# A change to a kernel

A Trainium2 kernel in Tile for eight cores. Each change is traced through the code before it is run; then its result is given, and at the end why.

## The inputs

From the reference program:

~~~python
kernel_name = 'mk_seq_postln_d1_jaxref_r4_dea2df'
~~~

The reference program's inputs, by name, type and shape, before any split over the cores:

~~~text
L0_attn_x: bfloat16 [4, 1024, 256]
L0_attn_norm1_w: bfloat16 [256]
L0_attn_Wx: bfloat16 [256, 256]
L0_attn_Wy: bfloat16 [256, 256]
L0_attn_conv_w: bfloat16 [4, 256]
L0_attn_conv_b: bfloat16 [256]
L0_attn_Wi: bfloat16 [256, 256]
L0_attn_Wa: bfloat16 [256, 256]
L0_attn_lam: bfloat16 [256]
L0_attn_Wo: bfloat16 [256, 256]
L0_attn_norm2_w: bfloat16 [256]
L0_attn_Wg: bfloat16 [256, 1024]
L0_attn_Wu: bfloat16 [256, 1024]
L0_attn_Wd: bfloat16 [1024, 256]
L0_ffn_W1: bfloat16 [256, 1024]
L0_ffn_b1: bfloat16 [1024]
L0_ffn_W2: bfloat16 [1024, 256]
L0_ffn_b2: bfloat16 [256]
~~~

## The kernel

This version passes the check below. Lines that stand in the diff are not repeated here, as marked.

~~~python
import concourse.bass as bass
import concourse.tile as tile
from concourse import mybir
from concourse.masks import make_identity
F32 = mybir.dt.float32
BF = mybir.dt.bfloat16
ALU = mybir.AluOpType
ACT = mybir.ActivationFunctionType
AX = mybir.AxisListType
# ... lines 10 to 15 stand in the diff
class K:
    pass
def kernel(tc, ins, outs):
    nc = tc.nc
    with (
        tc.tile_pool(name="cst", bufs=1) as cst,
# ... lines 22 to 79 stand in the diff
    ones1 = cst.tile([1, 128], BF, name="ones1")
# ... lines 81 to 222 stand in the diff
        V.tensor_copy(out=k.snd[:, 0:2], in_=hl[:, :, 255])
        inc = cc.remote_dma_broadcast_einops(recv[c][:], k.snd[:], remote_sem=cc.sems[c], repeat="R p f -> S p R f")
# ... lines 225 to 395 stand in the diff
~~~

## The check

Each version is built for the chip and then run in the instruction-level simulator with its race detector on. The run must end, and the outputs must be finite and agree with the reference within bounds. A version can fail by a data race, a semaphore race, a deadlock, NaN or inf, wrong values, a read of memory that it has not written, or a refusal by the build. The simulator fills memory that was never written with NaN and refuses most reads of bytes that still belong to an earlier tile. Tile gives a tile its slot at its first write; tiles of one tag take their slots in the order in which the code first writes them, while other ready work may be reordered; a deadlock over slots is found when the kernel is built.

## Change 1, to the kernel above

~~~diff
--- before.py
+++ after.py
@@ -10,6 +10,7 @@
 ENG = mybir.EngineType
 EPS_RMS = 1e-6
 EPS_LN = 1e-5
+NWARM = 9
 GROUPS = [list(range(8))]
 def input_shard_spec():
     return {"L0_attn_x": (("core_a", "core_b"), None, None)}
@@ -22,58 +23,67 @@
         tc.tile_pool(name="sb", bufs=2) as sb,
         tc.tile_pool(name="ps", bufs=1, space=bass.MemoryType.PSUM) as ps,
     ):
-        recv = [cst.tile([128, 8, 4], F32, name=f"recv{c}") for c in range(2)]
+        recv = [cst.tile([128, 8, 6], F32, name=f"recv{c}") for c in range(2)]
         outg = [cst.tile([128, 8, 256], BF, name=f"outg{t}") for t in range(4)]
         with tc.collective(
             replica_groups=GROUPS,
             shared_outs=[r[:] for r in recv] + [o[:] for o in outg],
             sems=6,
         ) as cc:
-            with tc.manual_schedule(engines={ENG.PE, ENG.Activation, ENG.Pool, ENG.SP}):
+            with tc.manual_schedule(engines={ENG.PE, ENG.Activation, ENG.Pool, ENG.SP, ENG.DVE}):
                 body(tc, nc, ins, outs, cst, sb, ps, cc, recv, outg)
 def body(tc, nc, ins, outs, cst, sb, ps, cc, recv, outg):
     V, S, G, T = nc.vector, nc.scalar, nc.gpsimd, nc.tensor
     out = outs[0]
     x = ins["L0_attn_x"]
+    xh = cst.tile([36, 2, 256], BF, name="xh")
+    V.memset(xh[:].bitcast(F32), 0.0)
     xall = cst.tile([128, 8, 256], BF, name="xall")
     xv = x[0].rearrange("(n p) d -> p n d", p=128)
     nc.sync.dma_start(out=xall[:, 0:4, :], in_=xv[:, 0:4, :])
-    vec = cst.tile([24, 128], BF, name="vec")
-    nc.scalar.dma_start(out=vec[4:6, :], in_=ins["L0_attn_lam"].rearrange("(k p) -> k p", p=128))
-    nc.scalar.dma_start(out=vec[0:2, :], in_=ins["L0_attn_norm1_w"].rearrange("(k p) -> k p", p=128))
-    G.dma_start(out=vec[8:16, :], in_=ins["L0_attn_conv_w"].rearrange("t (k p) -> (t k) p", p=128))
-    G.dma_start(out=vec[2:4, :], in_=ins["L0_attn_conv_b"].rearrange("(k p) -> k p", p=128))
-    G.dma_start(out=vec[6:8, :], in_=ins["L0_attn_norm2_w"].rearrange("(k p) -> k p", p=128))
-    G.dma_start(out=vec[16:24, :], in_=ins["L0_ffn_b1"].rearrange("(k p) -> k p", p=128))
-    b2row = cst.tile([1, 256], BF, name="b2row")
+    veca = cst.tile([16, 128], BF, name="veca")
+    vecb = cst.tile([10, 128], BF, name="vecb")
+    def load_vec(eng, t, r0, nm):
+        eng.dma_start(out=t, in_=ins[nm].rearrange("(k p) -> k p", p=128))
+    load_vec(nc.scalar, veca[0:2, :], 0, "L0_attn_norm1_w")
+    load_vec(nc.scalar, veca[4:6, :], 0, "L0_attn_lam")
+    load_vec(nc.scalar, veca[2:4, :], 0, "L0_attn_conv_b")
+    nc.sync.dma_start(out=veca[8:16, :], in_=ins["L0_attn_conv_w"].rearrange("t (k p) -> (t k) p", p=128))
+    G.dma_start(out=xh[32:36, :, :], in_=x[0].rearrange("(s r) d -> r s d", r=256)[252:256, 1:3, :])
+    G.dma_start(out=xh[0:4, 1, :], in_=x[0].rearrange("(s r) d -> s r d", r=256)[0, 252:256, :])
     W = {}
-    def load_w(key, name, eng):
+    def load_w(key, name):
         w = ins[name]
         t = cst.tile([128, w.shape[0] // 128, w.shape[1]], BF, name="w_" + key)
-        eng.dma_start(out=t[:], in_=w.rearrange("(k p) n -> p k n", p=128))
+        nc.sync.dma_start(out=t[:], in_=w.rearrange("(k p) n -> p k n", p=128))
         W[key] = t
-    xh = cst.tile([6, 2, 256], BF, name="xh")
-    load_w("x", "L0_attn_Wx", nc.sync)
-    xs_ = x[0].rearrange("(s r) d -> s r d", r=256)
-    nc.sync.dma_start(out=xh[3:6, :, :], in_=x[0].rearrange("(s r) d -> r s d", r=256)[253:256, 1:3, :])
-    nc.sync.dma_start(out=xh[0:3, 1, :], in_=xs_[0, 253:256, :])
-    load_w("a", "L0_attn_Wa", nc.sync)
-    load_w("i", "L0_attn_Wi", nc.sync)
-    load_w("y", "L0_attn_Wy", nc.sync)
+    load_w("x", "L0_attn_Wx")
     nc.sync.dma_start(out=xall[:, 4:8, :], in_=xv[:, 4:8, :])
-    load_w("o", "L0_attn_Wo", nc.sync)
-    load_w("g", "L0_attn_Wg", nc.sync)
-    load_w("u", "L0_attn_Wu", nc.sync)
-    load_w("d", "L0_attn_Wd", nc.sync)
-    load_w("1", "L0_ffn_W1", nc.sync)
-    load_w("2", "L0_ffn_W2", nc.sync)
+    load_w("y", "L0_attn_Wy")
+    load_w("a", "L0_attn_Wa")
+    load_w("i", "L0_attn_Wi")
+    load_w("o", "L0_attn_Wo")
+    load_w("g", "L0_attn_Wg")
+    load_w("u", "L0_attn_Wu")
+    load_vec(nc.sync, vecb[0:2, :], 0, "L0_attn_norm2_w")
+    load_vec(nc.sync, vecb[2:10, :], 0, "L0_ffn_b1")
+    b2row = cst.tile([1, 256], BF, name="b2row")
     nc.sync.dma_start(out=b2row[:], in_=ins["L0_ffn_b2"].rearrange("(o n) -> o n", o=1))
+    load_w("d", "L0_attn_Wd")
+    load_w("1", "L0_ffn_W1")
+    load_w("2", "L0_ffn_W2")
+    S.preload_act_table(ACT.Sqrt)
     pid = nc.partition_id()
     half = pid % 2
+    pair = pid // 2
     zero = cst.tile([128, 512], BF, name="zero")
-    V.memset(zero[:], 0.0)
+    V.memset(zero[:].bitcast(F32), 0.0)
     nhalf = cst.tile([128, 2], F32, name="nhalf")
     V.memset(nhalf[:], -0.5)
+    epsr = cst.tile([128, 1], F32, name="epsr")
+    V.memset(epsr[:], EPS_RMS)
+    ms1 = [cst.tile([128, 3], F32, name=f"ms1{c}") for c in range(2)]
+    V.memset(ms1[0][:], 1.0)
     hsel = cst.tile([128, 2], F32, name="hsel")
     V.memset(hsel[:, 0:1], 0.0)
     V.memset(hsel[:, 1:2], 1.0)
@@ -81,142 +91,155 @@
     V.memset(ones1[:], 1.0)
     ident = cst.tile([128, 128], BF, name="ident")
     make_identity(nc, ident[:])
-    G.memset(xh[0:3, 0, :], 0.0)
     hf = cst.tile([128, 1], F32, name="hf")
     V.tensor_copy(out=hf[:], in_=hsel[:, bass.ds(half, 1)])
-    def mm_tile(nm):
-        return ps.tile([128, 2, 256], F32, name=nm, tag="mm", bufs=4)
+    def mm_tile(nm, shape=(128, 2, 256)):
+        return ps.tile(list(shape), F32, name=nm, tag="mm", bufs=4)
     def tok_tile(nm):
         return ps.tile([128, 2, 256], F32, name=nm, tag="tok", bufs=2)
-    def tp_tile(nm):
-        return ps.tile([128, 2, 256], BF, name=nm, tag="tp", bufs=2)
-    warm = mm_tile("warm")
-    for i in range(9):
+    def tp_tile(nm, w=256):
+        return ps.tile([128, 2, w], BF, name=nm, tag="tp", bufs=2)
+    warm = tok_tile("warm")
+    for i in range(NWARM):
         T.matmul(warm[:].rearrange("p a b -> p (a b)"), lhsT=zero[:, 0:128], rhs=zero[:], start=True, stop=True)
-    vps = ps.tile([128, 24], BF, name="vps", tag="tp", bufs=2)
-    T.transpose(vps[:], vec[:], ident[0:24, 0:24])
-    vf = cst.tile([128, 24], F32, name="vf")
-    V.tensor_copy(out=vf[:], in_=vps[:])
-    n1w, cb, lam, n2w, b1 = vf[:, 0:2], vf[:, 2:4], vf[:, 4:6], vf[:, 6:8], vf[:, 16:24]
-    spl = cst.tile([128, 2], F32, name="spl")
-    S.activation(out=spl[:], in_=lam, func=ACT.Softplus)
-    sp4 = cst.tile([128, 2], F32, name="sp4")
-    V.tensor_scalar(out=sp4[:], in0=spl[:], scalar1=-4.0, scalar2=None, op0=ALU.mult)
-    sp4b = cst.tile([128, 2], F32, name="sp4b")
-    V.tensor_scalar(out=sp4b[:], in0=spl[:], scalar1=-1024.0, scalar2=None, op0=ALU.mult)
-    def rstd_of(ms, eps, shape, nm):
-        ve = sb.tile(shape, F32, name="ve" + nm)
-        r = sb.tile(shape, F32, name="rs" + nm)
-        G.tensor_scalar(out=ve[:], in0=ms, scalar1=eps, scalar2=None, op0=ALU.add)
-        G.tensor_tensor(out=r[:], in0=ve[:], in1=nhalf[0 : shape[0], 0 : shape[1]], op=ALU.pow)
-        return r
     C = [K(), K()]
-    def front_a(c):
-        k = C[c]
-        k.xt = [xall[:, bass.ds(half * 2 + (4 * c + n), 1), :].rearrange("p a b -> p (a b)") for n in range(2)]
-        ms = sb.tile([128, 2], F32, name="ms1")
+    for c in range(2):
+        C[c].xt = [xall[:, bass.ds(half * 2 + (4 * c + n), 1), :].rearrange("p a b -> p (a b)") for n in range(2)]
+    def stats(c):
+        k = C[c]
         junk = sb.tile([128, 2, 256], BF, name="junk")
+        junkh = sb.tile([36, 256], BF, name="junkh")
         V.tensor_tensor_reduce(out=junk[:, 0, :], in0=k.xt[0], in1=k.xt[0], scale=1.0 / 256, scalar=0.0,
-                               op0=ALU.mult, op1=ALU.add, accum_out=ms[:, 0:1])
-        S.activation(out=junk[:, 1, :], in_=k.xt[1], func=ACT.Square, scale=1.0 / 16, accum_out=ms[:, 1:2])
-        r = rstd_of(ms[:], EPS_RMS, [128, 2], "1")
-        xn = sb.tile([128, 2, 256], BF, name="xn")
-        tp = tp_tile("tp1")
-        for n in range(2):
-            V.tensor_scalar(out=xn[:, n, :], in0=k.xt[n], scalar1=r[:, n : n + 1], scalar2=None, op0=ALU.mult)
-        for n in range(2):
+                               op0=ALU.mult, op1=ALU.add, accum_out=ms1[c][:, 0:1])
+        S.activation(out=junk[:, 1, :], in_=k.xt[1], func=ACT.Square, scale=1.0 / 16, accum_out=ms1[c][:, 1:2])
+        if c == 0:
+            k.xhv = xh[:, bass.ds(half, 1), :].rearrange("p a b -> p (a b)")
+            V.tensor_tensor_reduce(out=junkh[:], in0=k.xhv, in1=k.xhv, scale=1.0 / 256, scalar=0.0,
+                                   op0=ALU.mult, op1=ALU.add, accum_out=ms1[c][0:36, 2:3])
+    xnh = cst.tile([36, 256], BF, name="xnh")
+    def rstd1(c):
+        k = C[c]
+        w = 3 - c
+        sd = sb.tile([128, 3], F32, name="sd")
+        S.activation(out=sd[:, 0:w], in_=ms1[c][:, 0:w], func=ACT.Sqrt, bias=epsr[:])
+        k.r1 = sb.tile([128, 3], F32, name="rs1")
+        V.reciprocal(out=k.r1[:, 0:w], in_=sd[:, 0:w])
+        k.xn = sb.tile([128, 2, 256], BF, name="xn")
+        for n in range(2):
+            V.tensor_scalar(out=k.xn[:, n, :], in0=k.xt[n], scalar1=k.r1[:, n : n + 1], scalar2=None, op0=ALU.mult)
+        if c == 0:
+            V.tensor_scalar(out=xnh[:], in0=k.xhv, scalar1=k.r1[0:36, 2:3], scalar2=None, op0=ALU.mult)
+    def tp1(c):
+        k = C[c]
+        k.tp = tp_tile("tp1", 260)
+        b = 32 * c
+        for kk in range(2):
+            fs = slice(kk * 128, kk * 128 + 128)
+            for n in range(2):
+                T.transpose(k.tp[:, kk, 4 + n * 128 : 4 + n * 128 + 128], k.xn[:, n, fs], ident[:])
+            T.transpose(k.tp[:, kk, 0:4], xnh[b : b + 4, fs], ident[b : b + 4, b : b + 4])
+    def vecs_a():
+        vps = ps.tile([128, 16], BF, name="vpsa", tag="tp", bufs=2)
+        T.transpose(vps[:], veca[:], ident[0:16, 0:16])
+        vf = cst.tile([128, 16], F32, name="vfa")
+        V.tensor_copy(out=vf[:], in_=vps[:])
+        return vf
+    def tT(c):
+        k = C[c]
+        k.tT = sb.tile([128, 2, 260], BF, name="tT")
+        V.tensor_scalar(out=k.tT[:, 0, 0:260], in0=k.tp[:, 0, :], scalar1=n1w[:, 0:1], scalar2=None, op0=ALU.mult)
+        if c == 0:
+            S.activation(out=k.tT[:, 1, :], in_=k.tp[:, 1, :], func=ACT.Copy, scale=n1w[:, 1:2])
+        else:
+            V.tensor_scalar(out=k.tT[:, 1, :], in0=k.tp[:, 1, :], scalar1=n1w[:, 1:2], scalar2=None, op0=ALU.mult)
+    def wx(c):
+        k = C[c]
+        k.xps = []
+        for e in range(2):
+            p = mm_tile("xps", (128, 260))
             for kk in range(2):
-                T.transpose(tp[:, kk, n * 128 : n * 128 + 128], xn[:, n, kk * 128 : kk * 128 + 128], ident[:])
-        k.tT = sb.tile([128, 2, 256], BF, name="tT")
-        V.tensor_scalar(out=k.tT[:, 0, :], in0=tp[:, 0, :], scalar1=n1w[:, 0:1], scalar2=None, op0=ALU.mult)
-        S.activation(out=k.tT[:, 1, :], in_=tp[:, 1, :], func=ACT.Copy, scale=n1w[:, 1:2])
-    def halo():
-        xhv = xh[:, bass.ds(half, 1), :].rearrange("p a b -> p (a b)")
-        ms = sb.tile([6, 1], F32, name="msh")
-        junk = sb.tile([6, 256], BF, name="junkh")
-        V.tensor_tensor_reduce(out=junk[:], in0=xhv, in1=xhv, scale=1.0 / 256, scalar=0.0,
-                               op0=ALU.mult, op1=ALU.add, accum_out=ms[:])
-        r = rstd_of(ms[:], EPS_RMS, [6, 1], "h")
-        xn = sb.tile([6, 256], BF, name="xnh")
-        V.tensor_scalar(out=xn[:], in0=xhv, scalar1=r[:], scalar2=None, op0=ALU.mult)
-        tp = ps.tile([128, 2, 8], BF, name="tph", tag="tp", bufs=2)
-        for kk in range(2):
-            T.transpose(tp[:, kk, 0:6], xn[:, kk * 128 : kk * 128 + 128], ident[0:6, 0:6])
-        tTh = sb.tile([128, 2, 6], BF, name="tTh")
-        for kk in range(2):
-            V.tensor_scalar(out=tTh[:, kk, :], in0=tp[:, kk, 0:6], scalar1=n1w[:, kk : kk + 1], scalar2=None, op0=ALU.mult)
-        xp = ps.tile([128, 2, 6], F32, name="xph", tag="tok", bufs=2)
-        for e in range(2):
-            for kk in range(2):
-                T.matmul(xp[:, e, :], lhsT=W["x"][:, kk, e * 128 : e * 128 + 128], rhs=tTh[:, kk, :], start=kk == 0, stop=kk == 1)
-        for c in range(2):
-            C[c].xb = cst.tile([128, 2, 259], BF, name=f"xb{c}")
-            V.tensor_copy(out=C[c].xb[:, :, 0:3], in_=xp[:, :, 3 * c : 3 * c + 3])
+                T.matmul(p[:], lhsT=W["x"][:, kk, e * 128 : e * 128 + 128], rhs=k.tT[:, kk, :], start=kk == 0, stop=kk == 1)
+            k.xps.append(p)
+    def xb(c):
+        k = C[c]
+        k.xb = sb.tile([128, 2, 260], BF, name="xb")
+        if c == 0:
+            S.activation(out=k.xb[:, 0, :], in_=k.xps[0][:], func=ACT.Copy)
+        else:
+            V.tensor_copy(out=k.xb[:, 0, :], in_=k.xps[0][:])
+        V.tensor_copy(out=k.xb[:, 1, :], in_=k.xps[1][:])
+    def conv(c):
+        k = C[c]
+        k.cps = mm_tile("cps")
+        for e in range(2):
+            for t in range(4):
+                T.matmul(k.cps[:, e, :], lhsT=dg[:, t * 2 + e, :], rhs=k.xb[:, e, t + 1 : t + 257], start=t == 0, stop=t == 3)
     def proj(w, rhs, nm):
         p = mm_tile(nm)
         for e in range(2):
             for kk in range(2):
-                T.matmul(p[:, e, :], lhsT=W[w][:, kk, e * 128 : e * 128 + 128], rhs=rhs[:, kk, :], start=kk == 0, stop=kk == 1)
+                T.matmul(p[:, e, :], lhsT=W[w][:, kk, e * 128 : e * 128 + 128], rhs=rhs(kk), start=kk == 0, stop=kk == 1)
         return p
-    def front_x(c):
-        k = C[c]
-        p = proj("x", k.tT, "xps")
-        S.activation(out=k.xb[:, :, 3:259], in_=p[:], func=ACT.Copy)
-    def front_conv(c):
-        k = C[c]
-        p = mm_tile("cps")
-        for e in range(2):
-            for t in range(4):
-                T.matmul(p[:, e, :], lhsT=dg[:, t * 2 + e, :], rhs=k.xb[:, e, t : t + 256], start=t == 0, stop=t == 3)
+    main = slice(4, 260)
+    def y_mm(c):
+        k = C[c]
+        k.yp = proj("y", lambda kk: k.tT[:, kk, main], "yp")
+    def xc_(c):
+        k = C[c]
         k.xc = sb.tile([128, 2, 256], BF, name="xc")
-        V.tensor_scalar(out=k.xc[:, 0, :], in0=p[:, 0, :], scalar1=cb[:, 0:1], scalar2=None, op0=ALU.add)
-        S.activation(out=k.xc[:, 1, :], in_=p[:, 1, :], func=ACT.Identity, bias=cb[:, 1:2])
+        for e in range(2):
+            if c == 0:
+                V.tensor_scalar(out=k.xc[:, e, :], in0=k.cps[:, e, :], scalar1=cb[:, e : e + 1], scalar2=None, op0=ALU.add)
+            else:
+                S.activation(out=k.xc[:, e, :], in_=k.cps[:, e, :], func=ACT.Identity, bias=cb[:, e : e + 1])
     def gates_mm(c):
         k = C[c]
-        k.zr = proj("a", k.xc, "zr")
-        k.zi = proj("i", k.xc, "zi")
-    def y_mm(c):
-        k = C[c]
-        yp = proj("y", k.tT, "yp")
+        k.zr = proj("a", lambda kk: k.xc[:, kk, :], "zr")
+        k.zi = proj("i", lambda kk: k.xc[:, kk, :], "zi")
+    def y_evac0():
+        k = C[0]
         k.y = sb.tile([128, 2, 256], BF, name="y")
-        S.activation(out=k.y[:], in_=yp[:], func=ACT.Copy)
+        V.tensor_copy(out=k.y[:], in_=k.yp[:])
         y2 = sb.tile([128, 2, 256], BF, name="y2")
         G.tensor_tensor(out=y2[:], in0=k.y[:], in1=k.y[:], op=ALU.mult)
         G.tensor_scalar(out=y2[:], in0=y2[:], scalar1=0.044715, scalar2=1.0, op0=ALU.mult, op1=ALU.add)
         k.q = sb.tile([128, 2, 256], BF, name="q")
         G.tensor_tensor(out=k.q[:], in0=y2[:], in1=k.y[:], op=ALU.mult)
-    def gates1(c):
-        k = C[c]
-        tr = sb.tile([128, 2, 256], F32, name="tr")
-        S.activation(out=tr[:], in_=k.zr[:], func=ACT.Tanh, scale=0.5)
-        ti = sb.tile([128, 2, 256], BF, name="ti")
-        S.activation(out=ti[:], in_=k.zi[:], func=ACT.Tanh, scale=0.5)
+    def act_gates(c):
+        k = C[c]
+        k.tr = sb.tile([128, 2, 256], F32, name="tr")
+        k.ti = sb.tile([128, 2, 256], BF, name="ti")
         k.a = sb.tile([128, 2, 256], F32, name="a")
-        for e in range(2):
-            S.activation(out=k.a[:, e, :], in_=tr[:, e, :], func=ACT.Exp, scale=sp4[:, e : e + 1], bias=sp4[:, e : e + 1])
-        sq = sb.tile([128, 2, 256], F32, name="sq")
-        S.activation(out=sq[:], in_=k.a[:], func=ACT.Square)
+        if c == 0:
+            S.activation(out=k.tr[:], in_=k.zr[:], func=ACT.Tanh, scale=0.5)
+        else:
+            sm = sb.tile([128, 2], F32, name="sm")
+            for e in range(2):
+                S.activation(out=k.tr[:, e, :], in_=k.zr[:, e, :], func=ACT.Tanh, scale=0.5, accum_out=sm[:, e : e + 1])
+        for e in range(2):
+            S.activation(out=k.a[:, e, :], in_=k.tr[:, e, :], func=ACT.Exp, scale=sp4[:, e : e + 1], bias=sp4[:, e : e + 1])
+        S.activation(out=k.ti[:], in_=k.zi[:], func=ACT.Tanh, scale=0.5)
+        if c == 1:
+            for e in range(2):
+                S.activation(out=k.snd[:, 4 + e : 5 + e], in_=sm[:, e : e + 1], func=ACT.Exp, scale=sp4[:, e : e + 1], bias=sp4b[:, e : e + 1])
+    def dve_m(c):
+        k = C[c]
         k.m = sb.tile([128, 2, 256], F32, name="m")
-        V.tensor_scalar(out=k.m[:], in0=sq[:], scalar1=1.0, scalar2=-1e-12, op0=ALU.subtract, op1=ALU.min)
+        for e in range(2):
+            V.scalar_tensor_tensor(out=k.m[:, e, :], in0=k.a[:, e, :], scalar=-1.0, in1=k.a[:, e, :], op0=ALU.mult, op1=ALU.mult)
+        V.tensor_scalar(out=k.m[:], in0=k.m[:], scalar1=1.0, scalar2=1e-12, op0=ALU.add, op1=ALU.max)
+    def dve_u(c):
+        k = C[c]
         k.u = sb.tile([128, 2, 256], BF, name="u")
-        V.scalar_tensor_tensor(out=k.u[:], in0=ti[:], scalar=1.0, in1=k.xc[:], op0=ALU.add, op1=ALU.mult)
-        sm = sb.tile([128, 2], F32, name="sm")
-        V.tensor_reduce(out=sm[:], in_=tr[:], axis=AX.X, op=ALU.add)
-        k.snd = cst.tile([128, 4], F32, name=f"snd{c}")
-        for e in range(2):
-            S.activation(out=k.snd[:, 2 + e : 3 + e], in_=sm[:, e : e + 1], func=ACT.Exp, scale=sp4[:, e : e + 1], bias=sp4b[:, e : e + 1])
-    def ygelu(c):
-        k = C[c]
-        th = sb.tile([128, 2, 256], BF, name="th")
-        S.activation(out=th[:], in_=k.q[:], func=ACT.Tanh, scale=0.7978845608028654)
-        k.w = sb.tile([128, 2, 256], BF, name="wy")
-        V.scalar_tensor_tensor(out=k.w[:], in0=th[:], scalar=1.0, in1=k.y[:], op0=ALU.add, op1=ALU.mult)
-    def gates2(c):
-        k = C[c]
-        s = sb.tile([128, 2, 256], BF, name="s")
-        S.activation(out=s[:], in_=k.m[:], func=ACT.Sqrt, scale=-0.25)
+        V.scalar_tensor_tensor(out=k.u[:], in0=k.ti[:], scalar=1.0, in1=k.xc[:], op0=ALU.add, op1=ALU.mult)
+    def act_sqrt(c):
+        k = C[c]
+        k.s = sb.tile([128, 2, 256], BF, name="s")
+        S.activation(out=k.s[:], in_=k.m[:], func=ACT.Sqrt, scale=0.25)
+    def bscan(c):
+        k = C[c]
         k.b = sb.tile([128, 2, 256], BF, name="b")
-        V.tensor_tensor(out=k.b[:], in0=s[:], in1=k.u[:], op=ALU.mult)
+        V.tensor_tensor(out=k.b[:], in0=k.s[:], in1=k.u[:], op=ALU.mult)
         hl = sb.tile([128, 2, 256], F32, name="hl")
         for e in range(2):
             V.tensor_tensor_scan(out=hl[:, e, :], data0=k.a[:, e, :], data1=k.b[:, e, :], initial=0.0, op0=ALU.mult, op1=ALU.add)
@@ -225,171 +248,254 @@
         cc.wait_inc(cc.sems[c], inc, acquire=[recv[c][:]])
     def carry(c):
         k = C[c]
-        pr = sb.tile([128, 2, 4], F32, name="pr")
-        V.tensor_copy(out=pr[:], in_=recv[c][:].rearrange("p (b h) f -> p b h f", h=2)[:, bass.ds(pid // 2, 1), :, :].rearrange("p a h f -> p (a h) f"))
-        LA, PA, LB, PB = pr[:, 0, 0:2], pr[:, 0, 2:4], pr[:, 1, 0:2], pr[:, 1, 2:4]
+        rv = recv[c][:].rearrange("p (b h) f -> p b (h f)", h=2)[:, bass.ds(pair, 1), :].rearrange("p a f -> p (a f)")
         k.carry = sb.tile([128, 2], F32, name="carry")
         if c == 0:
-            V.tensor_scalar(out=k.carry[:], in0=LA, scalar1=hf[:], scalar2=None, op0=ALU.mult)
-            k.cA = cst.tile([128, 2], F32, name="cA")
-            V.tensor_tensor(out=k.cA[:], in0=LA, in1=PB, op=ALU.mult)
-            V.tensor_tensor(out=k.cA[:], in0=k.cA[:], in1=LB, op=ALU.add)
+            V.tensor_scalar(out=k.carry[:], in0=rv[:, 0:2], scalar1=hf[:], scalar2=None, op0=ALU.mult)
         else:
-            cA = C[0].cA
+            pr = sb.tile([128, 12], F32, name="pr")
+            V.tensor_copy(out=pr[:], in_=rv)
+            LA, PA, HB = pr[:, 0:2], pr[:, 4:6], pr[:, 8:10]
             d = sb.tile([128, 2], F32, name="dcar")
-            V.tensor_tensor(out=d[:], in0=PA, in1=cA[:], op=ALU.mult)
+            V.tensor_tensor(out=d[:], in0=PA, in1=HB, op=ALU.mult)
             V.tensor_tensor(out=d[:], in0=d[:], in1=LA, op=ALU.add)
-            V.tensor_tensor(out=d[:], in0=d[:], in1=cA[:], op=ALU.subtract)
-            V.scalar_tensor_tensor(out=k.carry[:], in0=d[:], scalar=hf[:], in1=cA[:], op0=ALU.mult, op1=ALU.add)
-    def rescan(c):
-        k = C[c]
-        hs = sb.tile([128, 2, 256], F32, name="hs")
-        k.hy = sb.tile([128, 2, 256], BF, name="hy")
-        for n in range(2):
-            sl = slice(n * 128, n * 128 + 128)
-            for e in range(2):
-                init = k.carry[:, e : e + 1] if n == 0 else hs[:, e, 127:128]
-                V.tensor_tensor_scan(out=hs[:, e, sl], data0=k.a[:, e, sl], data1=k.b[:, e, sl], initial=init, op0=ALU.mult, op1=ALU.add)
-            V.scalar_tensor_tensor(out=k.hy[:, :, sl], in0=hs[:, :, sl], scalar=0.5, in1=k.w[:, :, sl], op0=ALU.mult, op1=ALU.mult)
-    def wo(c):
-        k = C[c]
-        p = tok_tile("wop")
-        ms = sb.tile([128, 2], F32, name="ms2")
-        k.r0 = sb.tile([128, 2, 256], F32, name="r0")
-        un = sb.tile([128, 2, 256], BF, name="un")
-        for n in range(2):
-            T.matmul(p[:, n, :], lhsT=ident[:], rhs=k.xt[n], start=True, stop=False)
-            for kk in range(2):
-                T.matmul(p[:, n, :], lhsT=k.hy[:, kk, n * 128 : n * 128 + 128], rhs=W["o"][:, kk, :], start=False, stop=kk == 1)
-        for n in range(2):
-            junk = sb.tile([128, 256], BF, name="junk2")
-            S.activation(out=junk[:], in_=p[:, n, :], func=ACT.Square, scale=1.0 / 16, accum_out=ms[:, n : n + 1])
-        r = rstd_of(ms[:], EPS_RMS, [128, 2], "2")
-        for n in range(2):
-            V.tensor_scalar(out=un[:, n, :], in0=p[:, n, :], scalar1=r[:, n : n + 1], scalar2=None, op0=ALU.mult)
-        for n in range(2):
-            V.tensor_tensor(out=k.r0[:, n, :], in0=p[:, n, :], in1=k.xt[n], op=ALU.add)
-        tp = tp_tile("tp2")
-        for n in range(2):
-            for kk in range(2):
-                T.transpose(tp[:, kk, n * 128 : n * 128 + 128], un[:, n, kk * 128 : kk * 128 + 128], ident[:])
+            V.tensor_tensor(out=d[:], in0=d[:], in1=HB, op=ALU.subtract)
+            V.scalar_tensor_tensor(out=k.carry[:], in0=d[:], scalar=hf[:], in1=HB, op0=ALU.mult, op1=ALU.add)
+    def th0():
+        k = C[0]
+        k.th = sb.tile([128, 2, 256], BF, name="th")
+        S.activation(out=k.th[:], in_=k.q[:], func=ACT.Tanh, scale=0.7978845608028654)
+    def w0():
+        k = C[0]
+        k.w = sb.tile([128, 2, 256], BF, name="wy")
+        V.scalar_tensor_tensor(out=k.w[:], in0=k.th[:], scalar=1.0, in1=k.y[:], op0=ALU.add, op1=ALU.mult)
+    def yg1():
+        k = C[1]
+        k.w = sb.tile([128, 2, 256], BF, name="wy")
+        S.activation(out=k.w[:], in_=k.yp[:], func=ACT.Gelu_apprx_tanh)
+    def rescan(c, n):
+        k = C[c]
+        if n == 0:
+            k.hs = sb.tile([128, 2, 256], F32, name="hs")
+            k.hy = sb.tile([128, 2, 256], BF, name="hy")
+        sl = slice(n * 128, n * 128 + 128)
+        for e in range(2):
+            init = k.carry[:, e : e + 1] if n == 0 else k.hs[:, e, 127:128]
+            V.tensor_tensor_scan(out=k.hs[:, e, sl], data0=k.a[:, e, sl], data1=k.b[:, e, sl], initial=init, op0=ALU.mult, op1=ALU.add)
+        if c == 0:
+            V.scalar_tensor_tensor(out=k.hy[:, :, sl], in0=k.hs[:, :, sl], scalar=0.5, in1=k.w[:, :, sl], op0=ALU.mult, op1=ALU.mult)
+        else:
+            V.tensor_tensor(out=k.hy[:, :, sl], in0=k.hs[:, :, sl], in1=k.w[:, :, sl], op=ALU.mult)
+    def hfin0():
+        V.tensor_copy(out=C[1].snd[:, 2:4], in_=C[0].hs[:, :, 255])
+    def rstd_of(ms, eps, w, nm):
+        ve = sb.tile([128, w], F32, name="ve" + nm)
+        r = sb.tile([128, w], F32, name="rs" + nm)
+        G.tensor_scalar(out=ve[:], in0=ms, scalar1=eps, scalar2=None, op0=ALU.add)
+        G.tensor_tensor(out=r[:], in0=ve[:], in1=nhalf[:, 0:w], op=ALU.pow)
+        return r
+    def wo(c, n):
+        k = C[c]
+        if n == 0:
+            k.h1 = tok_tile("h1")
+            k.ms2 = sb.tile([128, 2], F32, name="ms2")
+        p = k.h1
+        T.matmul(p[:, n, :], lhsT=ident[:], rhs=k.xt[n], start=True, stop=False)
+        for kk in range(2):
+            T.matmul(p[:, n, :], lhsT=k.hy[:, kk, n * 128 : n * 128 + 128], rhs=W["o"][:, kk, :], start=False, stop=kk == 1)
+        junk = sb.tile([128, 256], BF, name="junk2")
+        S.activation(out=junk[:], in_=p[:, n, :], func=ACT.Square, scale=1.0 / 16, accum_out=k.ms2[:, n : n + 1])
+    def un(c):
+        k = C[c]
+        r = rstd_of(k.ms2[:], EPS_RMS, 2, "2")
+        k.un = sb.tile([128, 2, 256], BF, name="un")
+        V.tensor_scalar(out=k.un[:, 0, :], in0=k.h1[:, 0, :], scalar1=r[:, 0:1], scalar2=None, op0=ALU.mult)
+        S.activation(out=k.un[:, 1, :], in_=k.h1[:, 1, :], func=ACT.Copy, scale=r[:, 1:2])
+    def uT(c):
+        k = C[c]
+        tp = tp_tile("tp2", 256)
+        for kk in range(2):
+            for n in range(2):
+                T.transpose(tp[:, kk, n * 128 : n * 128 + 128], k.un[:, n, kk * 128 : kk * 128 + 128], ident[:])
         k.uT = sb.tile([128, 2, 256], BF, name="uT")
         V.tensor_scalar(out=k.uT[:, 0, :], in0=tp[:, 0, :], scalar1=n2w[:, 0:1], scalar2=None, op0=ALU.mult)
         S.activation(out=k.uT[:, 1, :], in_=tp[:, 1, :], func=ACT.Copy, scale=n2w[:, 1:2])
-    def gu(c):
-        k = C[c]
-        k.act = sb.tile([128, 8, 256], BF, name="act")
-        for jj in range(4):
-            g = mm_tile("gp")
+    def gu(c, jj):
+        k = C[c]
+        if jj == 0:
+            k.act = sb.tile([128, 8, 256], BF, name="act")
+        g = mm_tile("gp")
+        u = mm_tile("up")
+        for wt, p in (("g", g), ("u", u)):
             for j in range(2):
                 J = (jj * 2 + j) * 128
                 for kk in range(2):
-                    T.matmul(g[:, j, :], lhsT=W["g"][:, kk, J : J + 128], rhs=k.uT[:, kk, :], start=kk == 0, stop=kk == 1)
-            u = mm_tile("up")
-            for j in range(2):
-                J = (jj * 2 + j) * 128
-                for kk in range(2):
-                    T.matmul(u[:, j, :], lhsT=W["u"][:, kk, J : J + 128], rhs=k.uT[:, kk, :], start=kk == 0, stop=kk == 1)
-            gg = sb.tile([128, 2, 256], BF, name="gg", bufs=3)
-            S.activation(out=gg[:], in_=g[:], func=ACT.Gelu_apprx_tanh)
-            V.tensor_tensor(out=k.act[:, jj * 2 : jj * 2 + 2, :], in0=u[:], in1=gg[:], op=ALU.mult)
+                    T.matmul(p[:, j, :], lhsT=W[wt][:, kk, J : J + 128], rhs=k.uT[:, kk, :], start=kk == 0, stop=kk == 1)
+        gg = sb.tile([128, 2, 256], BF, name="gg", bufs=3)
+        S.activation(out=gg[:], in_=g[:], func=ACT.Gelu_apprx_tanh)
+        V.tensor_tensor(out=k.act[:, jj * 2 : jj * 2 + 2, :], in0=u[:], in1=gg[:], op=ALU.mult)
+    def down(c):
+        k = C[c]
+        for n in range(2):
+            T.matmul(k.h1[:, n, :], lhsT=ident[:], rhs=k.xt[n], start=False, stop=False)
+            for j in range(8):
+                T.matmul(k.h1[:, n, :], lhsT=k.act[:, j, n * 128 : n * 128 + 128], rhs=W["d"][:, j, :], start=False, stop=j == 7)
     def ln_stats(src, n, mv):
         st = sb.tile([128, 6], F32, name="st")
         V.bn_stats(out=st[:], in_=src)
         V.bn_aggr(out=mv[:, n, :], in_=st[:])
-    def down(c):
-        k = C[c]
-        p = tok_tile("dp")
-        r1 = sb.tile([128, 2, 256], F32, name="r1")
+    def ln1(c):
+        k = C[c]
         mv = sb.tile([128, 2, 2], F32, name="mv")
         k.x1 = sb.tile([128, 2, 256], BF, name="x1")
         for n in range(2):
-            for j in range(8):
-                T.matmul(p[:, n, :], lhsT=k.act[:, j, n * 128 : n * 128 + 128], rhs=W["d"][:, j, :], start=j == 0, stop=j == 7)
-        for n in range(2):
-            V.tensor_tensor(out=r1[:, n, :], in0=p[:, n, :], in1=k.r0[:, n, :], op=ALU.add)
-            ln_stats(r1[:, n, :], n, mv)
-        r = rstd_of(mv[:, :, 1], EPS_LN, [128, 2], "3")
-        for n in range(2):
-            V.tensor_scalar(out=k.x1[:, n, :], in0=r1[:, n, :], scalar1=mv[:, n, 0:1], scalar2=r[:, n : n + 1], op0=ALU.subtract, op1=ALU.mult)
+            ln_stats(k.h1[:, n, :], n, mv)
+        r = rstd_of(mv[:, :, 1], EPS_LN, 2, "3")
+        for n in range(2):
+            V.tensor_scalar(out=k.x1[:, n, :], in0=k.h1[:, n, :], scalar1=mv[:, n, 0:1], scalar2=r[:, n : n + 1], op0=ALU.subtract, op1=ALU.mult)
     def x1T(c):
         k = C[c]
-        tp = tp_tile("tp3")
-        for n in range(2):
-            for kk in range(2):
+        tp = tp_tile("tp3", 256)
+        for kk in range(2):
+            for n in range(2):
                 T.transpose(tp[:, kk, n * 128 : n * 128 + 128], k.x1[:, n, kk * 128 : kk * 128 + 128], ident[:])
         k.x1T = sb.tile([128, 2, 256], BF, name="x1T")
-        V.tensor_copy(out=k.x1T[:], in_=tp[:])
-    def w1(c):
-        k = C[c]
-        k.h = sb.tile([128, 8, 256], BF, name="h")
-        for jj in range(4):
-            p = mm_tile("hp")
-            for j in range(2):
-                J = (jj * 2 + j) * 128
-                for kk in range(2):
-                    T.matmul(p[:, j, :], lhsT=W["1"][:, kk, J : J + 128], rhs=k.x1T[:, kk, :], start=kk == 0, stop=kk == 1)
-            a, b = jj * 2, jj * 2 + 1
-            S.activation(out=k.h[:, a, :], in_=p[:, 0, :], func=ACT.Relu, bias=b1[:, a : a + 1])
-            V.tensor_scalar(out=k.h[:, b, :], in0=p[:, 1, :], scalar1=b1[:, b : b + 1], scalar2=0.0, op0=ALU.add, op1=ALU.max)
+        V.tensor_copy(out=k.x1T[:, 0, :], in_=tp[:, 0, :])
+        S.activation(out=k.x1T[:, 1, :], in_=tp[:, 1, :], func=ACT.Copy)
+    def w1(c, jj):
+        k = C[c]
+        if jj == 0:
+            k.h = sb.tile([128, 8, 256], BF, name="h")
+        p = mm_tile("hp")
+        for j in range(2):
+            J = (jj * 2 + j) * 128
+            for kk in range(2):
+                T.matmul(p[:, j, :], lhsT=W["1"][:, kk, J : J + 128], rhs=k.x1T[:, kk, :], start=kk == 0, stop=kk == 1)
+        a, b = jj * 2, jj * 2 + 1
+        S.activation(out=k.h[:, a, :], in_=p[:, 0, :], func=ACT.Relu, bias=b1[:, a : a + 1])
+        V.tensor_scalar(out=k.h[:, b, :], in0=p[:, 1, :], scalar1=b1[:, b : b + 1], scalar2=0.0, op0=ALU.add, op1=ALU.max)
     def w2(c):
         k = C[c]
         p = tok_tile("op")
-        mv = sb.tile([128, 2, 2], F32, name="mv2")
+        k.op = p
         for n in range(2):
             T.matmul(p[:, n, :], lhsT=ident[:], rhs=k.x1[:, n, :], start=True, stop=False)
             T.matmul(p[:, n, :], lhsT=ones1[:], rhs=b2row[:], start=False, stop=False)
             for j in range(8):
                 T.matmul(p[:, n, :], lhsT=k.h[:, j, n * 128 : n * 128 + 128], rhs=W["2"][:, j, :], start=False, stop=j == 7)
+    def ln2(c):
+        k = C[c]
+        mv = sb.tile([128, 2, 2], F32, name="mv2")
+        rr = []
+        for n in range(2):
+            ln_stats(k.op[:, n, :], n, mv)
         for n in range(2):
             t = 2 * c + n
-            ln_stats(p[:, n, :], n, mv)
-            r = rstd_of(mv[:, n, 1:2], EPS_LN, [128, 1], "4")
-            o = sb.tile([128, 256], BF, name="o")
-            V.tensor_scalar(out=o[:], in0=p[:, n, :], scalar1=mv[:, n, 0:1], scalar2=r[:], op0=ALU.subtract, op1=ALU.mult)
+            r = rstd_of(mv[:, n, 1:2], EPS_LN, 1, "4")
+            o = sb.tile([128, 256], BF, name="o", bufs=4)
+            V.tensor_scalar(out=o[:], in0=k.op[:, n, :], scalar1=mv[:, n, 0:1], scalar2=r[:], op0=ALU.subtract, op1=ALU.mult)
             inc = cc.remote_dma_broadcast_einops(outg[t][:], o[:], remote_sem=cc.sems[2 + t], repeat="R p f -> S p R f")
             cc.wait_inc(cc.sems[2 + t], inc, acquire=[outg[t][:]])
             ov = out.rearrange("b (c h n p) d -> c n p b h d", c=2, h=2, n=2)[c, n]
             og = outg[t][:].rearrange("p (b h) d -> p b h d", h=2)
             for h in range(2):
                 nc.sync.dma_start(out=ov[:, :, h, :], in_=og[:, :, h, :])
-    front_a(0)
-    halo()
-    front_x(0)
+    for c in range(2):
+        C[c].snd = cst.tile([128, 6], F32, name=f"snd{c}")
+        V.memset(C[c].snd[:], 0.0)
+    stats(0)
+    vfa = vecs_a()
+    n1w, cb, lam = vfa[:, 0:2], vfa[:, 2:4], vfa[:, 4:6]
+    rstd1(0)
     dg = cst.tile([128, 8, 128], BF, name="dg")
     G.tensor_tensor(
         out=dg[:],
         in0=ident[:].unsqueeze(1).broadcast_to([128, 8, 128]),
-        in1=vf[:, 8:16].unsqueeze(2).broadcast_to([128, 8, 128]),
+        in1=vfa[:, 8:16].unsqueeze(2).broadcast_to([128, 8, 128]),
         op=ALU.mult,
     )
-    front_conv(0)
+    tp1(0)
+    tT(0)
+    stats(1)
+    wx(0)
+    xb(0)
+    y_mm(0)
+    rstd1(1)
+    spl = cst.tile([128, 2], F32, name="spl")
+    S.activation(out=spl[:], in_=lam, func=ACT.Softplus)
+    S.preload_act_table(ACT.Exp)
+    conv(0)
+    xc_(0)
+    tp1(1)
+    y_evac0()
+    sp4 = cst.tile([128, 2], F32, name="sp4")
+    V.tensor_scalar(out=sp4[:], in0=spl[:], scalar1=-4.0, scalar2=None, op0=ALU.mult)
+    sp4b = cst.tile([128, 2], F32, name="sp4b")
+    V.tensor_scalar(out=sp4b[:], in0=spl[:], scalar1=-1024.0, scalar2=None, op0=ALU.mult)
     gates_mm(0)
-    front_a(1)
-    gates1(0)
-    front_x(1)
-    front_conv(1)
-    y_mm(0)
+    tT(1)
+    act_gates(0)
+    wx(1)
+    dve_m(0)
+    xb(1)
+    dve_u(0)
+    act_sqrt(0)
+    bscan(0)
+    conv(1)
+    xc_(1)
     gates_mm(1)
-    ygelu(0)
-    gates2(0)
     y_mm(1)
-    gates1(1)
-    ygelu(1)
+    th0()
+    act_gates(1)
+    w0()
     carry(0)
-    rescan(0)
-    wo(0)
-    gates2(1)
-    gu(0)
+    rescan(0, 0)
+    rescan(0, 1)
+    hfin0()
+    wo(0, 0)
+    wo(0, 1)
+    dve_m(1)
+    dve_u(1)
+    vpsb = ps.tile([128, 10], BF, name="vpsb", tag="tp", bufs=2)
+    T.transpose(vpsb[:], vecb[:], ident[0:10, 0:10])
+    vfb = cst.tile([128, 10], F32, name="vfb")
+    V.tensor_copy(out=vfb[:], in_=vpsb[:])
+    n2w, b1 = vfb[:, 0:2], vfb[:, 2:10]
+    act_sqrt(1)
+    un(0)
+    uT(0)
+    bscan(1)
+    yg1()
+    gu(0, 0)
+    gu(0, 1)
     carry(1)
-    rescan(1)
+    rescan(1, 0)
+    gu(0, 2)
+    rescan(1, 1)
+    gu(0, 3)
+    wo(1, 0)
+    wo(1, 1)
     down(0)
-    wo(1)
-    gu(1)
+    un(1)
+    uT(1)
+    ln1(0)
+    gu(1, 0)
+    gu(1, 1)
+    gu(1, 2)
     x1T(0)
-    w1(0)
+    gu(1, 3)
+    w1(0, 0)
+    w1(0, 1)
+    w1(0, 2)
+    w1(0, 3)
     down(1)
+    ln1(1)
     w2(0)
+    ln2(0)
     x1T(1)
-    w1(1)
+    w1(1, 0)
+    w1(1, 1)
+    w1(1, 2)
+    w1(1, 3)
     w2(1)
+    ln2(1)
~~~

### Trace

1. Hunks in order.
 - NWARM: the warm-up count becomes a constant, still 9.
 - `recv` grows to [128, 8, 6], and DVE joins the manual schedule.
 - Loads: `xh` becomes 36 rows; `vec` splits into `veca` (16 rows) and `vecb` (10 rows); the weights are reordered on SP.
 - Constants: `epsr` and `ms1` are new. `warm` moves from tag mm to tok.
 - Front: the halo joins the main path as 4 columns, so `tp1`, `tT` and `xb` are 260 wide.
 - Gates: split into stages, with `m` positive. `snd` has 6 columns, with h(final) at 2:4 and the product at 4:6.
 - Carry: chunk 1 uses a received HB.
 - Middle: `wo(c, n)` writes `h1` (tag tok), and `down` adds into that same `h1`. `r0` and `r1` are gone.
 - Tail: LN and output are split up, `o` gets 4 buffers, and the order of calls is rewritten.

2. Halo rows. `V.memset(xh[:].bitcast(F32), 0.0)` covers 36 rows. The two DMAs then fill rows 32:36 (both halves) and rows 0:4 (half 1), so rows 0:4 of half 0 stay zero, and so do rows 4:32. Is column 2 of `ms1[0]` read unwritten in rows 36:128? `V.memset(ms1[0][:], 1.0)` writes it. `ms1[1]` is read with `w = 2` only. Every byte read has a writer.

3. Halo columns. Columns 0:4 hold tokens 252..255 of the preceding segment, and the main columns start at 4. The convolution reads `k.xb[:, e, t + 1 : t + 257]`. For t=0, output 0 reads column 1 (token 253); for t=3, output 0 reads column 4 (its own token). Output 255 at t=3 reads column 259, the last. The four taps agree with the removed 259-wide form.

4. Transposes into `tp1`. A tile is 2·260·2 = 1040 bytes, inside one bank. Outputs start at bytes 0, 8, 264, 520, 528 and so on, all on 4-byte boundaries with even lengths, so each bf16 pair is an aligned word. For c=1 both `xnh[32:36]` and `ident[32:36, 32:36]` start at partition 32, which matches. Does clearing of written bits hurt here? Such transposes never accumulate, so it does not.

5. Slots, tag mm (4): xps, xps, yp0, cps0; then zr0 and zi0 take the two xps slots after `xb(0)`. wx(1) takes the yp0 and cps0 slots, whose readers `y_evac0` and `xc_(0)` stand earlier. cps1 follows zr0, zr1 follows zi0 (both read in `act_gates(0)`), zi1 and yp1 follow the two xps of `xb(1)`. `gu(0, 0)` and `gu(0, 1)` need cps1, zr1, zi1 and yp1; `yg1()`, the last of their readers, stands before `gu(0, 0)`. No cycle.

6. Slots, tags tok and tp (2 each). tok: warm, h1 of chunk 0, h1 of chunk 1 (after warm), op0 after `ln1(0)`, op1 after `ln1(1)`. Both LN calls precede the corresponding `w2`. tp: vpsa, tp1(0), tp1(1), vpsb, tp2(0), and each successor follows the reader of its predecessor but one. With all engines in code order, every needed release stands earlier in the text.

7. Carry. `rv` is [128, 12] for one pair: core A at 0:6, core B at 6:12. HB = 8:10 is B's columns 2:4, which `hfin0()` fills in `C[1].snd` before `bscan(1)` sends it. PA = 4:6 comes from `act_gates(1)`, also before the send. Core A gets HB; core B gets PA·HB + LA. For c=0 the unused columns are zero from `V.memset(C[c].snd[:], 0.0)`. The arithmetic is right.

8. Gate values. `m` = max(1 − a², 1e-12), and s = sqrt(0.25·m) equals the old sqrt(−0.25·m) with m negated. Chunk 0 keeps the 0.5 in `rescan`, with w = (1+th)·y; chunk 1 uses the complete gelu without 0.5. Consistent.

9. Accumulation in `h1`. The tile is [128, 2, 256] F32, 2·256·4 = 2048 bytes, exactly one bank; n=0 has columns 0..255 and n=1 columns 256..511. Which written bits stand when `down(0)` begins?
 - `wo(0, 0)`: `lhsT=ident[:], rhs=k.xt[n], start=True` clears the bank's bits and sets 0..255. The two `W["o"]` matmuls add. n=0 holds x + Wo.
 - `wo(0, 1)`: the same `start=True`, on columns 256..511. As the Trainium skill's PSUM page states, a first matmul clears the written bits of the whole 2 KiB bank over the quadrants it writes, not just its own columns. All 128 partitions are written, so bits 0..255 become clear; their data stays. Bits 256..511 are set.

10. Does anything set bits 0..255 again before `down(0)`? Between them only `un` and the Square read `h1`; the other PE work goes to mm and tp banks. VectorE and ScalarE do not change the bits in any case. So `T.matmul(k.h1[:, n, :], lhsT=ident[:], rhs=k.xt[n], start=False, stop=False)` at n=0 finds clear bits and overwrites: n=0 becomes x alone. The eight `W["d"]` matmuls then add, giving x + down. For n=1 the bits are set, giving 2x + Wo + down as intended.

11. Could this be harmless? The removed code formed `r0` = p + x in SBUF before adding down, so the required sum is 2x + Wo + down. Half n=0 of both chunks lacks x + Wo. LN removes mean and scale, but Wo is absent and down has doubled weight against x, so the result differs by much more than rounding. The reads in `un` happen while the data is intact, so `uT` is right and only the residual is lost. Every number stays finite.

12. Other groups. In `proj`, `wx`, `gu`, `w1` and `w2` a half's group is finished before the other half starts, and nothing adds to it later, so the same clear does nothing there. `h1` is alone in resuming a group after a neighbour's start.

13. Weighing. Tile orders same-bank accesses of different engines, and the slot order has no cycle. `S.preload_act_table` has no signature in the printed lines, and the Trainium skill does not name it; no finding rests on it. The certain fault, on every schedule and core, is the overwrite of `h1[:, 0, :]` at the first matmul of `down`. The forecast is a finite but wrong output for the first 128 tokens of each 256-token chunk.

Verdict before the run: it gives wrong values (chance of passing: 8 in 100).

### Result

The version produced NaN or inf.

~~~text
concourse.bass_interp.WorkerFailure: Worker process crashed during simulation: 1 (exit code 1), 2 (exit code 1), 3 (exit code 1), 4 (exit code 1), 5 (exit code 1), 7 (exit code 1), 8 (exit code 1)
Worker 1 raised bass_rust.NonfiniteError: vpsa_200 has 256 nan elements, 12.5%
(The other workers' errors are in this exception's `raised`, and on stderr.)
~~~

## Trying a fix

Worker 1 finds 256 NaN elements in `vpsa_200`. `vps` is [128, 16], 2048 elements, and 256 is 12.5%: two columns of 128. `T.transpose(vps[:], veca[:], ident[0:16, 0:16])` makes each row of `veca` a column. The loads fill rows 0:2, 2:4, 4:6 and 8:16; `veca = cst.tile([16, 128], BF, name="veca")` leaves rows 6:8 unwritten, because norm2's rows moved to `vecb` and `conv_w` stayed at 8. The repair here gives those rows a value before the transpose. A memset of the whole tile before its loads keeps every later index, where packing to 14 rows would alter several. `vecb` has all 10 rows loaded. Behind this stands the fault of trace steps 9 and 10; `start=n == 0` in `wo` lets only the first half clear the shared bank.

~~~diff
--- before.py
+++ after.py
@@ -43,4 +43,5 @@
     nc.sync.dma_start(out=xall[:, 0:4, :], in_=xv[:, 0:4, :])
     veca = cst.tile([16, 128], BF, name="veca")
+    V.memset(veca[:], 0.0)
     vecb = cst.tile([10, 128], BF, name="vecb")
     def load_vec(eng, t, r0, nm):
@@ -301,5 +302,5 @@
             k.ms2 = sb.tile([128, 2], F32, name="ms2")
         p = k.h1
-        T.matmul(p[:, n, :], lhsT=ident[:], rhs=k.xt[n], start=True, stop=False)
+        T.matmul(p[:, n, :], lhsT=ident[:], rhs=k.xt[n], start=n == 0, stop=False)
         for kk in range(2):
             T.matmul(p[:, n, :], lhsT=k.hy[:, kk, n * 128 : n * 128 + 128], rhs=W["o"][:, kk, :], start=False, stop=kk == 1)
~~~

Rows 6:8 become zeros, so all 2048 elements of `vpsa` are finite, and the loads wait for the memset. In `h1`, the first half's start clears the bank; the second half finds clear bits, overwrites, and leaves the first half's bits set, so `down` adds to both. No tile or slot is added. The risks are a start-less first matmul in half 1 being handled differently, and a race or bound that the NaN hid. Chance of passing: 77 in 100.

The patched version stopped with an error in the simulator.

~~~text
concourse.bass_interp.WorkerFailure: Worker process crashed during simulation: 1 (exit code 1), 2 (exit code 1), 3 (exit code 1), 4 (exit code 1), 5 (exit code 1), 6 (exit code 1), 7 (exit code 1)
Worker 1 raised RuntimeError: I-388: start=False matmul into h1_381 outside an open accumulation group in that PSUM bank (none started, already stopped, or the data belongs to another group): missing start=True?
(The other workers' errors are in this exception's `raised`, and on stderr.)
~~~

### A second try, on top of the first

The NaN is gone, so the memset was right. The first try's `wo` line fell short. Worker 1 reports I-388, a `start=False` matmul into `h1_381` with no open group. In `wo(0, 0)` the group ends at `stop=kk == 1`; with `start=n == 0`, the identity matmul of `wo(0, 1)` has `start=False`, so it has none to join. The change's `down` likewise begins with `start=False` after both groups stopped, so the slip stands there too. Restoring `start=True` in `wo` alone leaves `down` at fault. Here each group opens itself: `down` restarts each half and sums x twice, `hy` by `W["o"]`, and `act` by `W["d"]`, giving 2x + Wo + down in the same `h1`. Holding one group open across the reads by `un` and Square would rest on unshown handling.

~~~diff
--- before.py
+++ after.py
@@ -302,5 +302,5 @@
             k.ms2 = sb.tile([128, 2], F32, name="ms2")
         p = k.h1
-        T.matmul(p[:, n, :], lhsT=ident[:], rhs=k.xt[n], start=n == 0, stop=False)
+        T.matmul(p[:, n, :], lhsT=ident[:], rhs=k.xt[n], start=True, stop=False)
         for kk in range(2):
             T.matmul(p[:, n, :], lhsT=k.hy[:, kk, n * 128 : n * 128 + 128], rhs=W["o"][:, kk, :], start=False, stop=kk == 1)
@@ -339,5 +339,8 @@
         k = C[c]
         for n in range(2):
+            T.matmul(k.h1[:, n, :], lhsT=ident[:], rhs=k.xt[n], start=True, stop=False)
             T.matmul(k.h1[:, n, :], lhsT=ident[:], rhs=k.xt[n], start=False, stop=False)
+            for kk in range(2):
+                T.matmul(k.h1[:, n, :], lhsT=k.hy[:, kk, n * 128 : n * 128 + 128], rhs=W["o"][:, kk, :], start=False, stop=False)
             for j in range(8):
                 T.matmul(k.h1[:, n, :], lhsT=k.act[:, j, n * 128 : n * 128 + 128], rhs=W["d"][:, j, :], start=False, stop=j == 7)
~~~

Each half now starts, adds and stops before the other starts, so a cleared bit never meets a later addition. The rewrite in `down` waits for the reads by `un` and Square, which stand earlier. `hy` lives longer, but its tag has two buffers and only two tiles, so no slot wait arises. PE gains four matmuls per half-pair's `wo` share and two identity ones. What remains is a race or a bound that both faults hid. Chance of passing: 82 in 100.

The patched version passed the check.

The run confirms that both faults are cured in the simulator; it was not run on a chip. No run tested either hunk alone. The memset makes the `veca` loads wait, which packing to 14 rows would avoid. The patch gives up part of the change, the resumed sum: `down` computes x + Wo anew and keeps `hy` alive until then. I-388 names no call; that `wo(0, 1)` raised it is inferred from code order.

## Why change 1 failed

First fault: a tile that is transposed whole, with the result then read whole, needs a writer for every row. The rule comes from the check as stated. In the passing kernel `norm2_w` filled the rows between `lam` and `conv_w`, so `vec` had no gap.

Columns 6 and 7 of `vfa` have no consumer: `n1w`, `cb` and `lam` stop at column 6, and `dg` begins at 8. The count in the message shows that in the simulator the NaN stayed in those two columns. Whether stale bytes there would also stay in them on a chip was not run.

Second fault: by the Trainium skill's PSUM page a start clears the written bits of its whole bank over the quadrants it writes, so a sum begun there before its neighbour's start cannot be resumed, stopped or not. The second run adds a rule of the simulator, as its message puts it: a `start=False` matmul like those in this kernel needs an open accumulation group in that PSUM bank. The removed code met both by adding `r0` from SBUF after `down` had stopped.

The trace in hindsight. No step visited the rows of `veca`. Step 1 noted "`veca` (16 rows)", and step 2 closed with "Every byte read has a writer" after checking only `xh` and `ms1`. Listing the four destinations beside `veca[:]` in `vecs_a` would have shown the gap at 6:8. Step 13 therefore missed the first fault, since `vecs_a()` runs before `down(0)`, and step 11's "Every number stays finite" is false in the simulator for `vpsa`, as is step 13's forecast of a finite output.

The second fault, in steps 9 to 11, rests on the skill's PSUM page. One sentence of step 10 is false: the other PE work before `down(0)` does not all go to mm and tp banks, since `wo(1, 0)` and `wo(1, 1)` write the `h1` of chunk 1, in tag tok. That tile has the other tok bank, so the bits of chunk 0 are untouched and the conclusion holds. Change 1 as written never reached `down`, so its wrong values were not seen in a run. By the rule of the second run the simulator would have refused that `down`, which begins with `start=False` after both groups have stopped. The second run stopped on the first try's own `start=n == 0`; by the skill's bit rule that form would sum rightly, yet the simulator wants an open group. The patched version starts every group afresh and passed. The slot order in steps 5 and 6 recounts correctly.

To carry over. When a packed tile is split and one vector moves out, list the row ranges still loaded and compare them with every whole-tile read. A gap under a whole-tile read fails this check if the resulting columns are read, as by the copy into `vfa`, even if nothing uses them after that. When a PSUM sum is to be resumed, look for a neighbour's start in its bank and quadrants since its last addition, which clears its bits on the chip, and for a stop, after which this simulator refuses a `start=False` matmul like those in this kernel until a start opens a group there again.
